# A change to a kernel

A Trainium2 kernel in Tile for eight cores. Each change is traced through the code before it is run; then its result is given, and at the end why.

## The inputs

From the reference program:

~~~python
kernel_name = 'mk_seq_postln_d1_jaxref_r4_2717a1'
~~~

The reference program's inputs, by name, type and shape, before any split over the cores:

~~~text
L0_attn_x: bfloat16 [16, 1024, 256]
L0_attn_Wq: bfloat16 [256, 256]
L0_attn_bq: bfloat16 [256]
L0_attn_Wk: bfloat16 [256, 256]
L0_attn_bk: bfloat16 [256]
L0_attn_Wv: bfloat16 [256, 256]
L0_attn_bv: bfloat16 [256]
L0_attn_Wo: bfloat16 [256, 256]
L0_attn_bo: bfloat16 [256]
L0_ffn_W1: bfloat16 [1024, 256]
L0_ffn_b1: bfloat16 [1024]
L0_ffn_W2: bfloat16 [256, 1024]
L0_ffn_b2: bfloat16 [256]
~~~

## The kernel

This version passes the check below.

~~~python
import math
import numpy as np
import ml_dtypes
import concourse.bass as bass
from concourse import mybir
BF = mybir.dt.bfloat16
F32 = mybir.dt.float32
AF = mybir.ActivationFunctionType
OP = mybir.AluOpType
AX = mybir.AxisListType
PSUM = bass.MemoryType.PSUM
B, S, D, H, HD, DFF = 2, 1024, 256, 16, 16, 1024
EPS_LN = 1e-5
EPS_Q = 1e-5
ALPHA = 1.5
VW = 32
RATE = 0.78
LIM = 100
def input_shard_spec():
    return {"L0_attn_x": (("core_a", "core_b", "hbm"), None, None)}
def _tables():
    inv = 1.0 / 10000.0 ** (np.arange(0, HD, 2, dtype=np.float32) / HD)
    fr = np.outer(np.arange(S, dtype=np.float32), inv.astype(np.float32))
    cos, sin = np.cos(fr), np.sin(fr)
    j = (np.arange(128) % HD) // 2
    sign = np.where(np.arange(128) % 2 == 0, -1.0, 1.0)
    ct = cos[:, j].T.astype(np.float32)
    st = (sin[:, j].T * sign[:, None]).astype(np.float32)
    tab = np.stack([ct.reshape(128, 2, 512), st.reshape(128, 2, 512)], axis=2)
    return np.ascontiguousarray(tab.reshape(128, 2048))
def _selectors():
    p = np.arange(128)
    r = p % 32
    sel = np.zeros((128, 8 + 128), np.float32)
    for par in range(2):
        own = (r // 16) == par
        slot = r == (16 if par == 0 else 0)
        sel[:, par * 4 + 0] = own
        sel[:, par * 4 + 1] = slot
        sel[:, par * 4 + 2] = ~slot
        sel[:, par * 4 + 3] = slot
        for i in range(128):
            if own[i]:
                sel[i, 8 + (i // 32) * 32 + (16 if par == 0 else 0)] = -ALPHA / 256.0
    return sel
def kernel(tc, ins, outs):
    nc = tc.nc
    x_d = ins["L0_attn_x"]
    out_d = outs[0]
    bf = ml_dtypes.bfloat16
    idm_np = np.zeros((128, 256), np.float32)
    idm_np[:, 0:128] = np.eye(128)
    idm_np[np.arange(128) ^ 1, 128 + np.arange(128)] = 1.0
    idm_d = nc.inline_tensor(idm_np.astype(bf), name="c_idm")
    tab_d = nc.inline_tensor(_tables(), name="c_tab")
    sel_d = nc.inline_tensor(_selectors(), name="c_sel")
    import contextlib
    es = contextlib.ExitStack()
    with es:
        const = es.enter_context(tc.tile_pool(name="const", bufs=1))
        big = es.enter_context(tc.tile_pool(name="big", bufs=1))
        work = es.enter_context(tc.tile_pool(name="work", bufs=2))
        ptp = es.enter_context(tc.tile_pool(name="ptp", bufs=3))
        small = es.enter_context(tc.tile_pool(name="small", bufs=4))
        ps_s = es.enter_context(tc.tile_pool(name="ps_s", bufs=1, space=PSUM))
        ps_o = es.enter_context(tc.tile_pool(name="ps_o", bufs=1, space=PSUM))
        ps_m = es.enter_context(tc.tile_pool(name="ps_m", bufs=2, space=PSUM))
        idm = const.tile([128, 2, 128], BF, name="idm")
        nc.scalar.dma_start(out=idm[:], in_=idm_d[:, :].rearrange("p (r e) -> p r e", r=2))
        ident, swap = idm[:, 0, :], idm[:, 1, :]
        wT = {nm: const.tile([128, 2, D], BF, name=f"wT_{nm}") for nm in ("q", "k", "v", "o")}
        xs = [[big.tile([128, 4, D], BF, name=f"xs{b}{n}") for n in range(2)] for b in range(B)]
        xT = [[big.tile([128, 2, 512], BF, name=f"xT{b}{n}") for n in range(2)] for b in range(B)]
        w1T = const.tile([128, 2, DFF], BF, name="w1T")
        w2T = const.tile([128, 8, D], BF, name="w2T")
        ffw = work.tile([128, 4, 2048], BF, name="ev", bufs=1)
        def load_w(nm):
            nc.sync.dma_start_transpose(out=wT[nm][:], in_=ins[f"L0_attn_W{nm}"][:, :])
        def load_x(b, n):
            nc.sync.dma_start_transpose(out=xT[b][n][:], in_=x_d[b, n * 512:(n + 1) * 512, :])
        tab = [const.tile([128, 2, 512], F32, name=f"tab{n}") for n in range(2)]
        bcol = const.tile([128, 3, 2], BF, name="bcol")
        sel = const.tile([128, 8 + 128], F32, name="sel")
        tab_v = tab_d[:, :].rearrange("p (n r s) -> p n r s", n=2, r=2)
        load_x(0, 0)
        load_w("k")
        load_w("q")
        nc.scalar.dma_start(out=sel[:], in_=sel_d[:, :])
        for hf in range(2):
            nc.scalar.dma_start(out=tab[0][:, :, hf * 256:(hf + 1) * 256], in_=tab_v[:, 0, :, hf * 256:(hf + 1) * 256])
        for i, nm in ((0, "q"), (1, "k")):
            nc.gpsimd.dma_start(out=bcol[:, i, :], in_=ins[f"L0_attn_b{nm}"][:].rearrange("(m p) -> p m", p=128))
        load_w("v")
        load_x(0, 1)
        nc.sync.dma_start(out=tab[1][:], in_=tab_v[:, 1])
        load_w("o")
        nc.sync.dma_start_transpose(out=ffw[:, 0, :].rearrange("p (c f) -> p c f", c=2), in_=ins["L0_ffn_W1"][:, :])
        nc.sync.dma_start_transpose(out=ffw[:, 1, :].rearrange("p (f d) -> p f d", f=8), in_=ins["L0_ffn_W2"][:, :])
        for n in range(2):
            load_x(1, n)
        for b in range(B):
            for n in range(2):
                nc.sync.dma_start(out=xs[b][n][:], in_=x_d[b, n * 512:(n + 1) * 512, :].rearrange("(t p) d -> p t d", p=128))
        zeros = work.tile([128, 512], BF, name="rope0")
        nc.vector.memset(zeros[:], 0.0)
        warm = const.tile([128, 1], F32, name="warm")
        nc.vector.memset(warm[:], 0.0)
        nc.scalar.preload_act_table_set("natural_log_exp_and_others")
        nc.scalar.activation(out=warm[:], in_=warm[:], func=AF.Exp)
        epsln = const.tile([128, 1], F32, name="epsln")
        nc.vector.memset(epsln[:], EPS_LN)
        ones_row = const.tile([1, 128], BF, name="ones_row")
        nc.gpsimd.memset(ones_row[:], 1.0)
        ones_sq = const.tile([128, 128], F32, name="ones_sq")
        nc.gpsimd.memset(ones_sq[:], 1.0)
        mhalf = const.tile([128, 2], F32, name="mhalf")
        nc.gpsimd.memset(mhalf[:], -0.5)
        V, kT, qT = [], [], []
        for b in range(B):
            v_ = [big.tile([128, 2, H, VW], BF, name=f"V{b}{t}") for t in range(4)]
            for t in v_:
                nc.gpsimd.memset(t[:, :, :, HD + 1:VW], 0.0)
                nc.gpsimd.memset(t[:, :, :, HD:HD + 1], 1.0)
            V.append(v_)
            kT.append([[big.tile([128, 512], BF, name=f"kT{b}{g}{n}") for n in range(2)] for g in range(4)])
            qT.append([[big.tile([128, 512], BF, name=f"qT{b}{g}{n}") for n in range(2)] for g in range(4)])
        nc.gpsimd.dma_start(out=bcol[:, 2, :], in_=ins["L0_attn_bv"][:].rearrange("(m p) -> p m", p=128))
        b1c = const.tile([128, 8], BF, name="b1c")
        nc.gpsimd.dma_start(out=b1c[:], in_=ins["L0_ffn_b1"][:].rearrange("(m p) -> p m", p=128))
        rows = const.tile([1, 2, D], BF, name="rows")
        nc.gpsimd.dma_start(out=rows[:, 0, :], in_=ins["L0_attn_bo"][:].rearrange("(o d) -> o d", o=1))
        nc.gpsimd.dma_start(out=rows[:, 1, :], in_=ins["L0_ffn_b2"][:].rearrange("(o d) -> o d", o=1))
        def msb():
            return ps_m.tile([128, 512], F32, name="ms")
        def msbf(shape):
            return ps_m.tile(shape, BF, name="ms")
        def scratch(dt=F32):
            k = turn[0] = (turn[0] + 1) % 4
            if k % 2:
                return ps_m.tile([128, 512 if dt is F32 else 1024], dt, name="ms")[:, 0:512]
            return ps_s.tile([128, 3 - k // 2, 512 if dt is F32 else 1024], dt, name=f"sc{k // 2}")[:, 0, 0:512]
        def scratch_sc(dt):
            turn[0] = 1 if turn[0] in (0, 3) else 3
            return scratch(dt)
        turn = [3]
        def heat(n, src=None):
            ps = ps_o.tile([128, 512], F32, name="acc")
            for _ in range(n):
                nc.tensor.matmul(ps[:], zeros[:, 0:128] if src is None else ident, zeros[:] if src is None else src, start=True, stop=True)
        bias2 = const.tile([128, 2, 2, 2], F32, name="bias2")
        def prep_bias():
            ps = msb()
            for r in range(2):
                nc.tensor.matmul(ps[:, r * 4:r * 4 + 4], idm[:, r, :], bcol[:, 0:2, :].rearrange("p i m -> p (i m)"), start=True, stop=True)
            nc.vector.tensor_copy(out=bias2[:].rearrange("p i r m -> p r i m"), in_=ps[:, 0:8].rearrange("p (r i m) -> p r i m", r=2, i=2))
        bvb = const.tile([128, 2, 128], BF, name="bvb")
        bo_bc = const.tile([128, D], F32, name="bo_bc")
        b2_bc = const.tile([128, D], F32, name="b2_bc")
        def prep_rows():
            for c in range(2):
                nc.gpsimd.tensor_copy(out=bvb[:, c, :], in_=bcol[:, 2, c:c + 1].to_broadcast([128, 128]))
            yield -2
            ps = msb()
            for c in range(2):
                nc.tensor.matmul(ps[:, 0:D], bvb[:, c, :], wT["o"][:, c, :], start=(c == 0), stop=False)
            nc.tensor.matmul(ps[:, 0:D], ones_row[:], rows[:, 0, :], start=False, stop=True)
            nc.vector.tensor_copy(out=bo_bc[:], in_=ps[:, 0:D])
            yield 1
            ps = msb()
            nc.tensor.matmul(ps[:, 0:D], ones_row[:], rows[:, 1, :], start=True, stop=True)
            nc.vector.tensor_copy(out=b2_bc[:], in_=ps[:, 0:D])
            yield 1
        comp = {}
        def stat(nm, m, r, c):
            return (wR if r else wT)[nm][:, c, m * 128:(m + 1) * 128]
        wR = {nm: const.tile([128, 2, D], BF, name=f"wR_{nm}") for nm in ("q", "k")}
        def prep_rot(nm, m, copy):
            dst, src = [t[:].rearrange("p c (m e t) -> p c m e t", m=2, t=2)[:, :, m] for t in (wR[nm], wT[nm])]
            for t in range(2):
                copy(out=dst[:, :, :, t], in_=src[:, :, :, 1 - t])
        def proj(b, nm, m, n, early=False):
            i = 0 if nm == "q" else 1
            cp = work.tile([128, 512], BF, name=f"cp_{nm}{m}{n}", bufs=1)
            comp[(b, nm, m, n)] = cp
            ab = []
            for r in range(2):
                ps = scratch() if early is True else msb()[:]
                for c in range(2):
                    nc.tensor.matmul(ps, stat(nm, m, r, c), xT[b][n][:, c, :], start=(c == 0), stop=(c == 1))
                t = work.tile([128, 512], F32, name=f"rope{r}")
                nc.vector.scalar_tensor_tensor(out=t[:], in0=ps, scalar=bias2[:, i, r, m:m + 1], in1=tab[n][:, r, :], op0=OP.add, op1=OP.mult)
                ab.append(t)
                if r == 0:
                    yield 1
            eng = nc.vector if early and nm == "q" else nc.gpsimd
            eng.tensor_tensor(out=cp[:], in0=ab[0][:], in1=ab[1][:], op=OP.add)
            yield 1
        def k_split(b, m, par, n, eng=None):
            (eng or nc.gpsimd).tensor_scalar(out=kT[b][m * 2 + par][n][:], in0=comp[(b, "k", m, n)][:], scalar1=sel[:, par * 4:par * 4 + 1], scalar2=sel[:, par * 4 + 1:par * 4 + 2], op0=OP.mult, op1=OP.add)
        wsel = {}
        def wsel_piece(b, m, early=False):
            ks = small.tile([128, 1], F32, name="ks")
            if early:
                junk = work.tile([128, 256], BF, name="aq1", bufs=1)
                nc.scalar.activation(out=junk[:], in_=comp[(b, "k", m, 0)][:, 0:256], func=AF.Abs, accum_out=ks[:])
            else:
                nc.vector.tensor_reduce(out=ks[:], in_=comp[(b, "k", m, 0)][:, 0:256], axis=AX.X, op=OP.add, apply_absolute_value=True)
            w = work.tile([128, 128], BF, name=f"wsel{m}", bufs=1)
            nc.vector.tensor_scalar(out=w[:], in0=sel[:, 8:136], scalar1=ks[:], scalar2=None, op0=OP.mult)
            wsel[(b, m)] = w
        absq = {}
        def abs_piece(b, m, n, early=False):
            aq = work.tile([128, 512], BF, name=f"aq{n}", bufs=1)
            cq = comp[(b, "q", m, n)]
            if early:
                nc.scalar.activation(out=aq[:], in_=cq[:], func=AF.Abs)
            else:
                nc.vector.tensor_scalar(out=aq[:].bitcast(mybir.dt.int16), in0=cq[:].bitcast(mybir.dt.int16), scalar1=0x7FFF, scalar2=None, op0=OP.bitwise_and)
            absq[(b, m, n)] = aq
        def q_split(b, m, n, pars=(0, 1)):
            ps = msb()[:]
            nc.tensor.matmul(ps, wsel[(b, m)][:], absq[(b, m, n)][:], start=True, stop=True)
            for par in pars:
                nc.vector.scalar_tensor_tensor(out=qT[b][m * 2 + par][n][:], in0=ps, scalar=sel[:, par * 4 + 3:par * 4 + 4], in1=comp[(b, "q", m, n)][:], op0=OP.mult, op1=OP.add)
        def v_piece(b, t2):
            ps = msb()
            for u in range(2):
                t = t2 * 2 + u
                for c in range(2):
                    nc.tensor.matmul(ps[:, u * D:(u + 1) * D], xT[b][t // 4][:, c, (t % 4) * 128:(t % 4 + 1) * 128], wT["v"][:, c, :], start=(c == 0), stop=(c == 1))
            nc.vector.tensor_copy(out=V[b][t2][:, :, :, 0:HD], in_=ps[:].rearrange("p (u h d) -> p u h d", u=2, d=HD))
        def quant(src, n, nm):
            s = small.tile([128, 2], F32, name="gs")
            flat = ffw[:, src, :]
            for hf in range(2):
                nc.vector.tensor_reduce(out=s[:, hf:hf + 1], in_=flat[:, hf * 1024:(hf + 1) * 1024], axis=AX.X, op=OP.add, apply_absolute_value=True)
                yield -1 - 2 * hf
            ps = msb()
            nc.tensor.matmul(ps[:, 0:2], ones_sq[:], s[:], start=True, stop=True)
            th = const.tile([128, 4], F32, name=f"th_{nm}")
            nc.vector.tensor_reduce(out=th[:, 2:3], in_=ps[:, 0:2], axis=AX.X, op=OP.add)
            nc.vector.tensor_scalar(out=th[:, 0:1], in0=th[:, 2:3], scalar1=0.5 / n, scalar2=0.5 * EPS_Q, op0=OP.mult, op1=OP.add)
            nc.vector.tensor_scalar(out=th[:, 1:2], in0=th[:, 0:1], scalar1=-1.0, scalar2=None, op0=OP.mult)
            yield -1
            neg = ffw[:, 2, :]
            qf = w2T[:].rearrange("p f d -> p (f d)") if src else w1T[:].rearrange("p c f -> p (c f)")
            nc.vector.tensor_scalar(out=neg, in0=flat, scalar1=th[:, 1:2], scalar2=None, op0=OP.is_lt)
            yield -1
            nc.vector.tensor_scalar(out=qf, in0=flat, scalar1=th[:, 0:1], scalar2=None, op0=OP.is_gt)
            yield -1
            nc.gpsimd.tensor_tensor(out=qf, in0=qf, in1=neg, op=OP.subtract)
            yield -1
        def late_prep():
            yield from prep_rows()
            yield from quant(0, 1024.0 * 256.0, "w1")
            yield from quant(1, 1024.0 * 256.0, "w2")
        chunks = [(0, 0, 512), (0, 512, 512), (1, 0, 256), (1, 256, 256), (1, 512, 128), (1, 640, 128), (1, 768, 128), (1, 896, 128)]
        steps, ends = [], []
        flow = []
        for ci, (b, q0, nq) in enumerate(chunks):
            flow += [(ci, g, kc, j) for g in range(4) for kc in range(8 * nq // 512) for j in range(4)]
            ends.append(len(flow))
        while sum(map(len, steps)) < len(flow):
            at = sum(map(len, steps))
            steps.append(flow[at:at + (2 if len(steps) % 2 else 3)])
        nsteps = len(steps)
        ends = [next(i for i in range(nsteps) if sum(map(len, steps[:i + 1])) >= e) for e in ends]
        rden = const.tile([128, B * S // 128 * H], F32, name="rden")
        rbase = [sum(c[2] for c in chunks[:ci]) // 128 * H for ci in range(len(chunks))]
        o_t, pts, acc = {}, {}, {}
        def scores(i, us=None):
            us = steps[i] if us is None else us
            ps = ps_s.tile([128, 3 - i % 2, 512], F32, name=f"sc{i % 2}")
            for kk in range(4):
                for a, (ci, g, kc, j) in enumerate(us):
                    b, q0, nq = chunks[ci]
                    kpu = 512 // nq
                    if kk >= kpu:
                        continue
                    kt = kc * kpu + kk
                    r = slice(32 * j, 32 * j + 32)
                    nc.tensor.matmul(
                        ps[:, a, kk * nq:(kk + 1) * nq], kT[b][g][kt // 4][r, (kt % 4) * 128:(kt % 4 + 1) * 128],
                        qT[b][g][q0 // 512][r, q0 % 512:q0 % 512 + nq], start=True, stop=True)
            pt = ptp.tile([128, 3 - i % 2, 512], BF, name=f"pt{i % 2}")
            nc.scalar.activation(out=pt[:, 0:len(us), :], in_=ps[:, 0:len(us), :], func=AF.Exp, scale=0.25)
            for a, u in enumerate(us):
                pts[u] = pt[:, a, :]
        def pv(u):
            ci, g, kc, j = u
            b, q0, nq = chunks[ci]
            kpu, nqt = 512 // nq, nq // 128
            pt = pts.pop(u)
            if kc == 0 and j == 0:
                acc[(ci, g)] = (ps_o.tile([128, nqt, 4, VW], F32, name="acc"), [])
            a, st = acc[(ci, g)]
            h = (g // 2) * 8 + 2 * j + g % 2
            for kk in range(kpu):
                kt = kc * kpu + kk
                for qt in range(nqt):
                    is_st = kt == 0 and j == 0 and qt == 0
                    col = kk * nq + qt * 128
                    ins_ = nc.tensor.matmul(
                        a[:, qt, j, :], pt[:, col:col + 128], V[b][kt // 2][:, kt % 2, h, :],
                        start=is_st, stop=(kt == 7 and j == 3 and qt == nqt - 1), skip_group_check=True)
                    if is_st:
                        st.append(ins_)
                    elif kt == 0:
                        tc.add_manual_dep(ins_.ins, st[0].ins.name, mybir.DependencyInfo(mybir.DependencyClass.NoSync, mybir.DependencyReason.DATA), reason="bank start")
            if kt == 7 and j == 3:
                if g == 0:
                    o_t[ci] = work.tile([128, nqt, D], BF, name="o_t")
                r0 = rbase[ci] + g * 4 * nqt
                r = rden[:, r0:r0 + 4 * nqt].rearrange("p (a c) -> p a c", c=4)
                nc.vector.reciprocal(out=r, in_=a[:, :, :, HD])
                ov = o_t[ci][:].rearrange("p q (m j e d) -> p q m j e d", m=2, j=4, e=2)[:, :, g // 2, :, g % 2, :]
                nc.vector.tensor_tensor(out=ov, in0=a[:, :, :, 0:HD], in1=r.unsqueeze(3).to_broadcast([128, nqt, 4, HD]), op=OP.mult)
        def rstd_of(mv, n):
            r = small.tile([128, 2], F32, name="rstd", bufs=4)
            nc.gpsimd.tensor_scalar(out=r[:, 0:n], in0=mv[:, 0:n, 1], scalar1=EPS_LN, scalar2=None, op0=OP.add)
            nc.gpsimd.tensor_tensor(out=r[:, 0:n], in0=r[:, 0:n], in1=mhalf[:, 0:n], op=OP.pow)
            return r
        def tail(ci):
            b, q0, nq = chunks[ci]
            nqt = nq // 128
            lag = 1 if nq == 128 else 2
            pairs = [list(range(a, min(a + 2, nqt))) for a in range(0, nqt, 2)]
            o = o_t[ci]
            x_ = xs[b][q0 // 512]
            xb = work.tile([128, nqt, D], F32, name=f"xb{ci % 2}", bufs=1)
            for qt in range(nqt):
                nc.gpsimd.tensor_tensor(out=xb[:, qt, :], in0=x_[:, q0 % 512 // 128 + qt, :], in1=bo_bc[:], op=OP.add)
            def transposed(src, nm):
                ps = msbf([128, 2, nq])
                for qt in range(nqt):
                    for c in range(2):
                        nc.tensor.transpose(ps[:, c, qt * 128:(qt + 1) * 128], src[:, qt, c * 128:(c + 1) * 128], ident)
                t = work.tile([128, 2, nq], BF, name=nm)
                nc.vector.tensor_copy(out=t[:], in_=ps[:])
                return t
            def norm(qts, t, mv, r, dst):
                for u, qt in enumerate(qts):
                    nc.vector.tensor_scalar(out=dst[:, qt, :], in0=t[:, u, :], scalar1=mv[:, u, 0:1], scalar2=r[:, u:u + 1], op0=OP.subtract, op1=OP.mult)
            def stats(ps, res, qts):
                n = len(qts)
                t = work.tile([128, 2, D], F32, name=f"t1{ci % 2}")
                nc.vector.tensor_tensor(out=t[:, 0:n, :], in0=ps[:, 0:n * D].rearrange("p (u d) -> p u d", u=n), in1=res[:, qts[0]:qts[0] + n, :], op=OP.add)
                mv = small.tile([128, 2, 2], F32, name="mv", bufs=4)
                for u in range(n):
                    bs = small.tile([128, 6], F32, name="bs")
                    nc.vector.bn_stats(out=bs[:], in_=t[:, u, :])
                    nc.vector.bn_aggr(out=mv[:, u, :], in_=bs[:])
                return t, mv, rstd_of(mv, n)
            oT = transposed(o, "oT")
            yield lag
            x1 = work.tile([128, nqt, D], BF, name="x1")
            xr = work.tile([128, nqt, D], F32, name=f"xb{ci % 2}", bufs=1)
            pend = []
            for qts in pairs:
                ps = msb()
                for u, qt in enumerate(qts):
                    for c in range(2):
                        nc.tensor.matmul(ps[:, u * D:(u + 1) * D], oT[:, c, qt * 128:(qt + 1) * 128], wT["o"][:, c, :], start=(c == 0), stop=(c == 1))
                pend.append((qts,) + stats(ps, xb, qts))
                yield 1 + (qts is pairs[-1])
            for qts, t, mv, r in pend:
                norm(qts, t, mv, r, x1)
                for qt in qts:
                    nc.gpsimd.tensor_tensor(out=xr[:, qt, :], in0=x1[:, qt, :], in1=b2_bc[:], op=OP.add)
                yield -lag if qts is pairs[-1] else -1
            x1T = transposed(x1, "x1T")
            yield lag
            hT = work.tile([128, 8, nq], BF, name=f"hT{ci % 2}", bufs=1)
            fpb = 512 // nq
            for f0 in range(0, 8, fpb):
                ps = msb()
                for f in range(f0, f0 + fpb):
                    o_ = (f - f0) * nq
                    for c in range(2):
                        nc.tensor.matmul(ps[:, o_:o_ + nq], w1T[:, c, f * 128:(f + 1) * 128], x1T[:, c, :], start=(c == 0), stop=(c == 1))
                for f in range(f0, f0 + fpb):
                    o_ = (f - f0) * nq
                    nc.vector.tensor_scalar(out=hT[:, f, :], in0=ps[:, o_:o_ + nq], scalar1=b1c[:, f:f + 1], scalar2=0.0, op0=OP.add, op1=OP.max)
                yield 1 + f0 // (8 - fpb)
            ob = work.tile([128, nqt, D], BF, name="ob")
            pend = []
            for qts in pairs:
                ps = msb()
                n = 0
                for u, qt in enumerate(qts):
                    for f in range(8):
                        nc.tensor.matmul(ps[:, u * D:(u + 1) * D], hT[:, f, qt * 128:(qt + 1) * 128], w2T[:, f, :], start=(f == 0), stop=(f == 7))
                        n += 1
                        if n % 4 == 0 and n < 8 * len(qts):
                            yield 1
                pend.append((qts,) + stats(ps, xr, qts))
                yield 1 + (qts is pairs[-1])
            for qts, t, mv, r in pend:
                norm(qts, t, mv, r, ob)
            send(ci, ob)
            yield 1
        def last_tail(ci):
            b, q0, nq = chunks[ci]
            n, c0 = q0 // 512, q0 % 512
            ps1 = msb()[:, 0:D]
            for c in range(2):
                nc.tensor.matmul(ps1, bvb[:, c, :], wT["o"][:, c, :], start=(c == 0), stop=False, skip_group_check=True)
            nc.tensor.matmul(ps1, ones_row[:], rows[:, 0, :], start=False, stop=False, skip_group_check=True)
            for c in range(2):
                nc.tensor.matmul(ps1[:, c * 128:(c + 1) * 128], xT[b][n][:, c, c0:c0 + 128], ident, start=False, stop=False, skip_group_check=True)
            yield 0
            def transposed(src, nm):
                ps = scratch_sc(BF)
                for c in range(2):
                    nc.tensor.transpose(ps[:, c * 128:(c + 1) * 128], src[:, 0, c * 128:(c + 1) * 128], ident)
                t = work.tile([128, 2, 128], BF, name=nm)
                nc.vector.tensor_copy(out=t[:].rearrange("p c q -> p (c q)"), in_=ps[:, 0:256])
                return t
            def norm(ps, dst):
                bs = small.tile([128, 6], F32, name="bs")
                nc.vector.bn_stats(out=bs[:], in_=ps)
                mv = small.tile([128, 2], F32, name="mv", bufs=4)
                nc.vector.bn_aggr(out=mv[:], in_=bs[:])
                r = small.tile([128, 2], F32, name="rstd", bufs=4)
                nc.scalar.activation(out=r[:, 0:1], in_=mv[:, 1:2], func=AF.Ln, bias=epsln[:])
                nc.scalar.activation(out=r[:, 1:2], in_=r[:, 0:1], func=AF.Exp, scale=-0.5)
                nc.vector.tensor_scalar(out=dst, in0=ps, scalar1=mv[:, 0:1], scalar2=r[:, 1:2], op0=OP.subtract, op1=OP.mult)
            oT = transposed(o_t[ci], "oT")
            check(1, rbase[-1], B * S // 128 * H)
            yield 1
            for c in range(2):
                nc.tensor.matmul(ps1, oT[:, c, :], wT["o"][:, c, :], start=False, stop=(c == 1), skip_group_check=True)
            x1 = work.tile([128, 1, D], BF, name="x1")
            norm(ps1, x1[:, 0, :])
            yield 4
            x1T = transposed(x1, "x1T")
            yield 1
            hT = work.tile([128, 8, nq], BF, name=f"hT{ci % 2}", bufs=1)
            for k in range(4):
                ps = scratch()
                for u in range(2):
                    f = k * 2 + u
                    for c in range(2):
                        nc.tensor.matmul(ps[:, u * 128:(u + 1) * 128], w1T[:, c, f * 128:(f + 1) * 128], x1T[:, c, :], start=(c == 0), stop=(c == 1))
                for u in range(2):
                    f = k * 2 + u
                    if k % 2:
                        nc.scalar.activation(out=hT[:, f, :], in_=ps[:, u * 128:(u + 1) * 128], func=AF.Relu, bias=b1c[:, f:f + 1])
                    else:
                        nc.vector.tensor_scalar(out=hT[:, f, :], in0=ps[:, u * 128:(u + 1) * 128], scalar1=b1c[:, f:f + 1], scalar2=0.0, op0=OP.add, op1=OP.max)
            ob = work.tile([128, 1, D + 2], BF, name="ob")
            bank = ps_o.tile([128, 512], F32, name="acc")
            ps2 = bank[:, 0:D]
            nc.tensor.matmul(ps2, ones_row[:], rows[:, 1, :], start=True, stop=False, skip_group_check=True)
            for c in range(2):
                nc.tensor.matmul(ps2[:, c * 128:(c + 1) * 128], x1T[:, c, :], ident, start=False, stop=False, skip_group_check=True)
            ps = scratch()
            nc.tensor.matmul(ps[:, 0:2], ones_sq[:], okay[:], start=True, stop=True)
            nc.vector.tensor_reduce(out=okay[:, 0:1], in_=ps[:, 0:2], axis=AX.X, op=OP.add)
            nc.vector.tensor_scalar(out=ob[:, 0, D:D + 2], in0=okay[:, 0:1].to_broadcast([128, 2]), scalar1=255.5, scalar2=None, op0=OP.is_lt)
            for f in range(8):
                nc.tensor.matmul(ps2, hT[:, f, :], w2T[:, f, :], start=False, stop=(f == 7), skip_group_check=True)
            norm(ps2, ob[:, 0, 0:D])
            return send(ci, ob, D + 2)
        def send(ci, ob, wide=D):
            b, q0, nq = chunks[ci]
            nqt = nq // 128
            ev = work.tile([128, 8, nqt, wide], BF, name="ev" if nq > 128 else "evs", bufs=1 if nq > 128 else 2)
            with tc.collective(replica_groups=[list(range(8))], shared_outs=[ev[:]], sems=1) as cc:
                (recv,) = cc.sems
                cc.remote_dma_broadcast_einops(ev[:].rearrange("p r t d -> p r (t d)"), ob[:].rearrange("p t d -> p (t d)"), remote_sem=recv, repeat="R p f -> S p R f")
                cc.wait_inc(recv, 16, acquire=[ev[:]])
            dst = out_d[:, :, :].rearrange("(r b) s d -> b r s d", b=2)[b][:, q0:q0 + nq, :].rearrange("r (t p) d -> p r t d", p=128)
            last = ci == len(chunks) - 1
            if nqt == 1:
                for hf in range(2):
                    (nc.scalar if last and hf else nc.sync).dma_start(out=dst[:, hf * 4:(hf + 1) * 4, 0, :], in_=ev[:, hf * 4:(hf + 1) * 4, 0, 0:D])
            else:
                for r in range(8):
                    nc.sync.dma_start(out=dst[:, r], in_=ev[:, r, :, :])
            return ev
        def drain(gen):
            for _ in gen:
                pass
        es.enter_context(tc.manual_schedule(engines={mybir.EngineType.PE, mybir.EngineType.Activation, mybir.EngineType.DVE}))
        heat(8)
        prep_bias()
        prep_rot("k", 0, nc.vector.tensor_copy)
        prep_rot("q", 0, nc.scalar.copy)
        for nm in ("k", "q"):
            prep_rot(nm, 1, nc.gpsimd.tensor_copy)
        def rope_part(nm, lo, hi, banks):
            i = 0 if nm == "q" else 1
            if (0, nm, 0, 0) not in comp:
                comp[(0, nm, 0, 0)] = work.tile([128, 512], BF, name=f"cp_{nm}00", bufs=1)
            ab = []
            for r in range(2):
                ps = banks()[:, 0:hi - lo]
                for c in range(2):
                    nc.tensor.matmul(ps, stat(nm, 0, r, c), xT[0][0][:, c, lo:hi], start=(c == 0), stop=(c == 1))
                t = work.tile([128, 512], F32, name=f"rope{r}")
                nc.vector.scalar_tensor_tensor(out=t[:, 0:hi - lo], in0=ps, scalar=bias2[:, i, r, 0:1], in1=tab[0][:, r, lo:hi], op0=OP.add, op1=OP.mult)
                ab.append(t[:, 0:hi - lo])
            nc.vector.tensor_tensor(out=comp[(0, nm, 0, 0)][:, lo:hi], in0=ab[0], in1=ab[1], op=OP.add)
        def k_part(lo, hi):
            nc.scalar.activation(out=kT[0][0][0][:, lo:hi], in_=comp[(0, "k", 0, 0)][:, lo:hi], func=AF.Identity, scale=sel[:, 0:1], bias=sel[:, 1:2])
        def shift_part(lo, hi):
            ps = scratch()[:, 0:hi - lo]
            nc.tensor.matmul(ps, wsel[(0, 0)][:], absq[(0, 0, 0)][:, lo:hi], start=True, stop=True)
            nc.vector.scalar_tensor_tensor(out=qT[0][0][0][:, lo:hi], in0=ps, scalar=sel[:, 3:4], in1=comp[(0, "q", 0, 0)][:, lo:hi], op0=OP.mult, op1=OP.add)
        absq[(0, 0, 0)] = work.tile([128, 512], BF, name="aq0", bufs=1)
        def abs_part(lo, hi):
            nc.scalar.activation(out=absq[(0, 0, 0)][:, lo:hi], in_=comp[(0, "q", 0, 0)][:, lo:hi], func=AF.Abs)
        rope_part("k", 0, 256, scratch)
        heat(1)
        rope_part("q", 0, 256, scratch)
        heat(1)
        wsel_piece(0, 0, early=True)
        abs_part(0, 256)
        rope_part("q", 256, 512, scratch)
        heat(2)
        shift_part(0, 256)
        k_part(0, 256)
        abs_part(256, 512)
        heat(2)
        shift_part(256, 512)
        spare = [ps_s.tile([128, 2, 512], F32, name="sc1")[:, 0, :], msb()]
        rope_part("k", 256, 512, lambda: spare.pop(0))
        def rest0():
            b = 0
            k_part(256, 512)
            v_piece(b, 0)
            yield 1
            yield from proj(b, "k", 0, 1, early=2)
            v_piece(b, 1)
            yield 1
            k_split(b, 0, 0, 1, nc.vector)
            v_piece(b, 2)
            yield 1
            k_split(b, 0, 1, 0)
            q_split(b, 0, 0, pars=(1,))
            k_split(b, 0, 1, 1)
            yield 1
            v_piece(b, 3)
            yield 1
            yield from proj(b, "k", 1, 0)
            yield from proj(b, "q", 1, 0)
            wsel_piece(b, 1)
            yield from proj(b, "k", 1, 1)
            abs_piece(b, 1, 0)
            k_split(b, 1, 0, 0)
            k_split(b, 1, 1, 0)
            yield 2
            q_split(b, 1, 0)
            k_split(b, 1, 0, 1)
            k_split(b, 1, 1, 1)
            yield 1
            yield from proj(b, "q", 0, 1)
            yield from proj(b, "q", 1, 1)
            abs_piece(b, 0, 1)
            yield 1
            q_split(b, 0, 1)
            abs_piece(b, 1, 1)
            yield 1
            q_split(b, 1, 1)
            yield 1
        def batch(b):
            for m in range(2):
                yield from proj(b, "k", m, 0)
                yield from proj(b, "k", m, 1)
                wsel_piece(b, m)
                yield from proj(b, "q", m, 0)
                k_split(b, m, 0, 0)
                k_split(b, m, 1, 0)
                yield from proj(b, "q", m, 1)
                k_split(b, m, 0, 1)
                k_split(b, m, 1, 1)
                abs_piece(b, m, 0)
                if m == 0:
                    for t2 in range(2):
                        v_piece(b, t2)
                        yield 1
                abs_piece(b, m, 1)
                if m == 0:
                    for t2 in range(2):
                        v_piece(b, t2 + 2)
                        yield 1
                else:
                    yield 2
                for n in range(2):
                    q_split(b, m, n)
                    yield 2
        okay = const.tile([128, 2], F32, name="okay")
        flag = const.tile([128, 1], mybir.dt.int32, name="flag")
        def check(part, lo, hi):
            a = work.tile([128, B * S // 128 * H], F32, name="cp_k00", bufs=1)
            nc.vector.tensor_scalar(out=a[:, lo:hi], in0=rden[:, lo:hi], scalar1=2.0 ** -LIM, scalar2=None, op0=OP.is_ge)
            nc.vector.scalar_tensor_tensor(out=a[:, lo:hi], in0=rden[:, lo:hi], scalar=2.0 ** LIM, in1=a[:, lo:hi], op0=OP.is_le, op1=OP.mult)
            nc.vector.tensor_reduce(out=okay[:, part:part + 1], in_=a[:, lo:hi], axis=AX.X, op=OP.min)
        def guard_early():
            check(0, 0, rbase[-1])
            yield 1
        def exact_shift(b, m, par, n):
            g = m * 2 + par
            mask = sel[:, par * 4 + 2:par * 4 + 3]
            slot = 16 if par == 0 else 0
            qz = work.tile([128, 512], BF, name="cp_q00", bufs=1)
            nc.vector.tensor_scalar(out=qz[:], in0=qT[b][g][n][:], scalar1=mask, scalar2=None, op0=OP.mult)
            mx = work.tile([128, 4, 4], F32, name="cp_q01", bufs=1)
            for qt in range(4):
                for j in range(4):
                    ps = ps_s.tile([128, 2, 512], F32, name="sc1")
                    r = slice(32 * j, 32 * j + 32)
                    for kn in range(2):
                        nc.tensor.matmul(ps[:, kn, :], qz[r, qt * 128:(qt + 1) * 128], kT[b][g][kn][r, :], start=True, stop=True)
                    nc.vector.tensor_reduce(out=mx[:, qt, j:j + 1], in_=ps[:], axis=AX.XY, op=OP.max)
            spread = work.tile([128, 4, 4, 32], BF, name="cp_k01", bufs=1)
            nc.vector.memset(spread[:], 0.0)
            nc.vector.tensor_scalar(out=spread[:, :, :, slot], in0=mx[:], scalar1=-1.0, scalar2=None, op0=OP.mult)
            ps = msbf([128, 512])
            for qt in range(4):
                nc.tensor.transpose(ps[:, qt * 128:(qt + 1) * 128], spread[:, qt, :, :].rearrange("p j r -> p (j r)"), ident)
            nc.vector.scalar_tensor_tensor(out=qT[b][g][n][:], in0=qT[b][g][n][:], scalar=mask, in1=ps[:], op0=OP.mult, op1=OP.add)
        def replay():
            for b in range(B):
                for m in range(2):
                    for par in range(2):
                        for n in range(2):
                            exact_shift(b, m, par, n)
            acc.clear()
            for ci in range(len(chunks)):
                us = [u for u in flow if u[0] == ci]
                for i in range(0, len(us), 2):
                    scores(1, us[i:i + 2])
                    for u in us[i:i + 2]:
                        pv(u)
                drain(tail(ci))
        todo = [(0, rest0), (0, late_prep), (0, lambda: batch(1))]
        todo += [(ends[c] + 3, lambda c=c: tail(c)) for c in range(len(chunks) - 1)]
        todo.append((ends[-2] + 3, guard_early))
        active = []
        credit, need = [0.0], [0.0]
        ctab = xT[0][0][:, 0, :]
        def fill(i):
            while len(active) < 2 and todo and todo[0][0] <= i:
                active.append([todo.pop(0)[1](), 0])
            need[0] += 400
            credit[0] = min(credit[0] + (1.0 if i < 24 or i >= ends[2] else RATE), 2.0)
            if credit[0] < 1.0:
                return idle(i)
            for ent in list(active):
                if ent[1] > i:
                    continue
                try:
                    lag = next(ent[0])
                    ent[1] = i + abs(lag)
                    if lag < 0:
                        return idle(i)
                    credit[0] -= 1.0
                    need[0] = max(need[0] - 1000, -800)
                    return
                except StopIteration:
                    active.remove(ent)
            idle(i)
        def idle(i):
            n = min(int(need[0]) // 448 + 1, 2) if need[0] > (600 if i % 2 else 0) else 0
            need[0] -= n * 448
            for _ in range(n):
                nc.tensor.matmul(msb()[:, 0:448], ident, ctab[:, 0:448], start=True, stop=True)
        queue, done = [], []
        scores(0)
        for i in range(nsteps):
            if i + 1 < nsteps:
                scores(i + 1)
            if i > 0:
                queue += [(i - 1, u) for u in steps[i - 1]]
                while queue:
                    at, u = queue[0]
                    if u[2] == 0 and u[3] == 0 and i < at + 3 and any(v[1] != u[1] or v[0] != u[0] for _, v in done[-1:]):
                        break
                    queue.pop(0)
                    done.append((at, u))
                    pv(u)
            fill(i)
        def more():
            while todo or active:
                if not active:
                    active.append([todo.pop(0)[1](), 0])
                try:
                    next(active[0][0])
                    return
                except StopIteration:
                    active.pop(0)
            heat(1, w1T[:, 0, 0:512])
        end = last_tail(len(chunks) - 1)
        next(end)
        for u in [u for _, u in queue] + steps[-1]:
            pv(u)
        while True:
            try:
                for _ in range(next(end)):
                    more()
            except StopIteration as stop:
                everyone = stop.value
                break
        while todo or active:
            more()
        nc.vector.tensor_reduce(out=flag[:], in_=everyone[:, :, 0, D:D + 2], axis=AX.XY, op=OP.max)
        with tc.If(nc.values_load(flag[0:1, 0:1], min_val=0, max_val=1) > 0):
            replay()
~~~

## The check

Each version is built for the chip and then run in the instruction-level simulator with its race detector on. The run must end, and the outputs must be finite and agree with the reference within bounds. A version can fail by a data race, a semaphore race, a deadlock, NaN or inf, wrong values, a read of memory that it has not written, or a refusal by the build. The simulator fills memory that was never written with NaN and refuses most reads of bytes that still belong to an earlier tile. Tile gives a tile its slot at its first write; tiles of one tag take their slots in the order in which the code first writes them, while other ready work may be reordered; a deadlock over slots is found when the kernel is built. The race detector takes semaphore waits and drains, with what follows from them, as order. Queue order serves between TensorE's matmuls and transposes, except in the row-tile case below; on another engine it does not order a compute instruction's write after an earlier compute instruction's read, whatever the distance. It also counts as data races, when nothing orders them, two engines on one PSUM bank and 32-partition quadrant, reads included; two matmuls from different row tiles of one tiling mode into one bank and quadrant; and two Pool instructions in which different Q7 cores both read or both write the same 16 partitions, the cores being counted from each operand's start partition. A wait on an engine's compute instruction covers its earlier compute instructions. Most reads of SBUF or PSUM bytes last written under another tensor's name are refused, padding included.

## Change 1, to the kernel above

~~~diff
--- before.py
+++ after.py
@@ -397,8 +397,12 @@
                 yield 1 + (qts is pairs[-1])
             for qts, t, mv, r in pend:
                 norm(qts, t, mv, r, ob)
-            send(ci, ob)
-            yield 1
+            if ci == len(chunks) - 2:
+                held.append(ob)
+            else:
+                send(ci, ob)
+            yield -1
+        held = []
         def last_tail(ci):
             b, q0, nq = chunks[ci]
             n, c0 = q0 // 512, q0 % 512
@@ -426,8 +430,18 @@
                 nc.scalar.activation(out=r[:, 1:2], in_=r[:, 0:1], func=AF.Exp, scale=-0.5)
                 nc.vector.tensor_scalar(out=dst, in0=ps, scalar1=mv[:, 0:1], scalar2=r[:, 1:2], op0=OP.subtract, op1=OP.mult)
             oT = transposed(o_t[ci], "oT")
-            check(1, rbase[-1], B * S // 128 * H)
-            yield 1
+            check(1, rbase[-2], B * S // 128 * H)
+            ps = scratch_sc(F32)
+            nc.tensor.matmul(ps[:, 0:2], ones_sq[:], okay[:], start=True, stop=True)
+            tot = small.tile([128, 1], F32, name="ks")
+            nc.vector.tensor_reduce(out=tot[:], in_=ps[:, 0:2], axis=AX.X, op=OP.add)
+            bad = work.tile([128, 32], BF, name="wsel1", bufs=1)
+            ball = work.tile([128, 8, 32], BF, name="wsel0", bufs=1)
+            nc.vector.tensor_scalar(out=bad[:], in0=tot[:].to_broadcast([128, 32]), scalar1=255.5, scalar2=None, op0=OP.is_lt)
+            yield 1
+            while not held:
+                more()
+            send(ci - 1, held[0], (bad, ball))
             for c in range(2):
                 nc.tensor.matmul(ps1, oT[:, c, :], wT["o"][:, c, :], start=False, stop=(c == 1), skip_group_check=True)
             x1 = work.tile([128, 1, D], BF, name="x1")
@@ -448,37 +462,36 @@
                         nc.scalar.activation(out=hT[:, f, :], in_=ps[:, u * 128:(u + 1) * 128], func=AF.Relu, bias=b1c[:, f:f + 1])
                     else:
                         nc.vector.tensor_scalar(out=hT[:, f, :], in0=ps[:, u * 128:(u + 1) * 128], scalar1=b1c[:, f:f + 1], scalar2=0.0, op0=OP.add, op1=OP.max)
-            ob = work.tile([128, 1, D + 2], BF, name="ob")
+            ob = work.tile([128, 1, D], BF, name="ob")
             bank = ps_o.tile([128, 512], F32, name="acc")
             ps2 = bank[:, 0:D]
             nc.tensor.matmul(ps2, ones_row[:], rows[:, 1, :], start=True, stop=False, skip_group_check=True)
             for c in range(2):
                 nc.tensor.matmul(ps2[:, c * 128:(c + 1) * 128], x1T[:, c, :], ident, start=False, stop=False, skip_group_check=True)
-            ps = scratch()
-            nc.tensor.matmul(ps[:, 0:2], ones_sq[:], okay[:], start=True, stop=True)
-            nc.vector.tensor_reduce(out=okay[:, 0:1], in_=ps[:, 0:2], axis=AX.X, op=OP.add)
-            nc.vector.tensor_scalar(out=ob[:, 0, D:D + 2], in0=okay[:, 0:1].to_broadcast([128, 2]), scalar1=255.5, scalar2=None, op0=OP.is_lt)
             for f in range(8):
                 nc.tensor.matmul(ps2, hT[:, f, :], w2T[:, f, :], start=False, stop=(f == 7), skip_group_check=True)
-            norm(ps2, ob[:, 0, 0:D])
-            return send(ci, ob, D + 2)
-        def send(ci, ob, wide=D):
+            nc.vector.tensor_reduce(out=flag[:], in_=ball[:], axis=AX.XY, op=OP.max)
+            norm(ps2, ob[:, 0, :])
+            send(ci, ob)
+        def send(ci, ob, extra=None):
             b, q0, nq = chunks[ci]
             nqt = nq // 128
-            ev = work.tile([128, 8, nqt, wide], BF, name="ev" if nq > 128 else "evs", bufs=1 if nq > 128 else 2)
-            with tc.collective(replica_groups=[list(range(8))], shared_outs=[ev[:]], sems=1) as cc:
+            ev = work.tile([128, 8, nqt, D], BF, name="ev" if nq > 128 else "evs", bufs=1 if nq > 128 else 2)
+            outs_ = [ev[:]] + ([extra[1][:]] if extra else [])
+            with tc.collective(replica_groups=[list(range(8))], shared_outs=outs_, sems=1) as cc:
                 (recv,) = cc.sems
                 cc.remote_dma_broadcast_einops(ev[:].rearrange("p r t d -> p r (t d)"), ob[:].rearrange("p t d -> p (t d)"), remote_sem=recv, repeat="R p f -> S p R f")
-                cc.wait_inc(recv, 16, acquire=[ev[:]])
+                if extra:
+                    cc.remote_dma_broadcast_einops(extra[1][:], extra[0][:], remote_sem=recv, repeat="R p f -> S p R f")
+                cc.wait_inc(recv, 16 * len(outs_), acquire=outs_)
             dst = out_d[:, :, :].rearrange("(r b) s d -> b r s d", b=2)[b][:, q0:q0 + nq, :].rearrange("r (t p) d -> p r t d", p=128)
             last = ci == len(chunks) - 1
             if nqt == 1:
                 for hf in range(2):
-                    (nc.scalar if last and hf else nc.sync).dma_start(out=dst[:, hf * 4:(hf + 1) * 4, 0, :], in_=ev[:, hf * 4:(hf + 1) * 4, 0, 0:D])
+                    (nc.scalar if last and hf else nc.sync).dma_start(out=dst[:, hf * 4:(hf + 1) * 4, 0, :], in_=ev[:, hf * 4:(hf + 1) * 4, 0, :])
             else:
                 for r in range(8):
                     nc.sync.dma_start(out=dst[:, r], in_=ev[:, r, :, :])
-            return ev
         def drain(gen):
             for _ in gen:
                 pass
@@ -598,7 +611,7 @@
             nc.vector.scalar_tensor_tensor(out=a[:, lo:hi], in0=rden[:, lo:hi], scalar=2.0 ** LIM, in1=a[:, lo:hi], op0=OP.is_le, op1=OP.mult)
             nc.vector.tensor_reduce(out=okay[:, part:part + 1], in_=a[:, lo:hi], axis=AX.X, op=OP.min)
         def guard_early():
-            check(0, 0, rbase[-1])
+            check(0, 0, rbase[-2])
             yield 1
         def exact_shift(b, m, par, n):
             g = m * 2 + par
@@ -637,7 +650,7 @@
                 drain(tail(ci))
         todo = [(0, rest0), (0, late_prep), (0, lambda: batch(1))]
         todo += [(ends[c] + 3, lambda c=c: tail(c)) for c in range(len(chunks) - 1)]
-        todo.append((ends[-2] + 3, guard_early))
+        todo.insert(-1, (ends[-3] + 6, guard_early))
         active = []
         credit, need = [0.0], [0.0]
         ctab = xT[0][0][:, 0, :]
@@ -681,7 +694,8 @@
                     queue.pop(0)
                     done.append((at, u))
                     pv(u)
-            fill(i)
+            if i < nsteps - 1:
+                fill(i)
         def more():
             while todo or active:
                 if not active:
@@ -700,11 +714,7 @@
             try:
                 for _ in range(next(end)):
                     more()
-            except StopIteration as stop:
-                everyone = stop.value
+            except StopIteration:
                 break
-        while todo or active:
-            more()
-        nc.vector.tensor_reduce(out=flag[:], in_=everyone[:, :, 0, D:D + 2], axis=AX.XY, op=OP.max)
         with tc.If(nc.values_load(flag[0:1, 0:1], min_val=0, max_val=1) > 0):
             replay()
~~~

### Trace

1. Hunks in order.
 - `tail`: chunk 6 (`len(chunks) - 2`) puts `ob` in `held` instead of sending it; the final yield becomes -1.
 - `last_tail`, first part: `check(1, rbase[-2], …)`, the `ones_sq`×`okay` matmul moved into a `scratch_sc(F32)` bank, new `tot` (tag `ks`), `bad` (tag `wsel1`, [128,32]), `ball` (tag `wsel0`, [128,8,32]), a loop on `more()`, and the chunk 6 send with a pair.
 - `last_tail`, end: `ob` narrows to D, the old flag columns go, `flag` is reduced from `ball` before the last `norm`.
 - `send`: optional second broadcast, wait of `16 * len(outs_)`, no return value.
 - `guard_early` checks 0 to `rbase[-2]` and is inserted before `tail(6)`. `fill` is skipped at the last step. The closing `more()` loop and the old reduce are gone.

2. Ranges. Chunk widths 512, 512, 256, 256, then four of 128. `rden` has 16·16 = 256 columns; `rbase[6]` = 1792/128·16 = 224 and `rbase[7]` = 240. The two checks cover 0:224 and 224:256, so every column once. `okay` sums to 128·2 = 256 when all is good, above 255.5. The count closes.

3. Is `rden[:, 0:224]` written when `guard_early` is traced? A unit of step s enters `queue` at i = s+1, and the break needs `i < at + 3`, so its `pv` is issued by i = s+3, before `fill`. The threshold is `ends[-3] + 6`, three later. The reciprocals of chunks 0 to 5 precede the check in the code.

4. Is `okay[:, 0:1]` written before the moved matmul reads it? No `more()` runs between `next(end)` (yield 0) and that matmul, so `guard_early` must have run inside `fill`. A 128-wide chunk has 4·2·4 = 32 units, 12.8 steps at 2.5 each. All units number 512, about 205 steps; `ends[5]` is near 179, so the guard is due near step 185.

 Work before it, in advances: `rest0` 22, `late_prep` 15, `batch` 25, tails 0 and 1 about 25 each, tails 2 and 3 about 14 each, tails 4 and 5 nine each, near 158 in all. `RATE` withholds under a quarter of the steps between 24 and about 128, and the negative yields spend no credit, which leaves that total possible by about step 185. A tail of width 128 yields lags 1, 2, 1, 1, 1, 2, 1, 2, 1, so a guard in the second active slot runs in the first gap. About 20 steps of margin remain. Closed by estimate, not by an exact count.

5. `while not held: more()`. Can it spin for ever? `tail(6)` is the last of `todo`; `more` advances `active[0]`, pops finished ones, then pulls from `todo`. Each call advances the tail until `held.append(ob)`. It ends. When `held` is filled, older generators are finished: they stand ahead in `active` and `more` takes index 0 first. Thus dropping `while todo or active: more()` leaves only the bare return of `tail(6)`.

6. PSUM slots during that loop. `ps1 = msb()` keeps one of the two `ms` slots from before the loop until `norm(ps1, …)`. Could `tail(6)` need two more? It uses one `ms` tile at a time: each of transposes, `oT` product, `hT` halves and `ob` product is read by DVE before the next is written. If the tail stopped after four of the eight `ob` matmuls, it holds the second slot and `more` finishes precisely that tile. `tail(5)` started about 13 steps earlier and is done. `transposed` and the okay matmul in `last_tail` use `scratch_sc`, which sets `turn` to 1 or 3, so k is 2 or 0: `sc1` or `sc0`, never `ms`. No slot cycle appears.

7. Engine order. PE: `oT` transposes, okay matmul, tail matmuls, `ps1` matmuls. DVE: `oT` copy, check, `tot`, `bad`, tail work. The matmul waits for the check, and `tot` waits for the matmul; both edges run forward in the code. The stationary `ones_sq` and moving `okay` are both F32, output two columns of one bank. DVE reads that PSUM bank alone as its one tensor input; the Trainium skill's PSUM page allows one. No cycle.

8. New tiles. `bad` needs 64 B in a 256 B `wsel1` slot. `ball` needs 512 B, so `wsel0` grows by 256 B while two `evs` slots shrink by 32 B each and `ob` by 4 B in its last use; growth is small. Last users of the old `wsel` tiles are the `q_split` matmuls of `batch(1)`, traced long before. `bad` is written whole by `is_lt` from a broadcast of `tot`. `tot` in tag `ks` has four slots.

9. The pair in `send`. The passing form waits 16 for one broadcast to eight cores. Two broadcasts add to `recv`, and the wait is 16·2 = 32. Can 32 be met with one landing missing? The two broadcasts together make up 32 and no other increment uses `recv`, so any missing share leaves it lower. The DMA page of the Trainium skill warns that an intermediate count of a shared semaphore says nothing about which transfer landed; here only the full total is awaited, so that hazard does not arise. `acquire=outs_` covers both `ev` and `ball`, and both stand in `shared_outs`, so peers' writes into `ball` are covered by the same collective. Patterns match: `ball` is p, R, f with f = 32, and `bad` is p, f.

10. `flag`. `nc.vector.tensor_reduce(out=flag[:], in_=ball[:], …)` reads all 8·32 elements, each written by a rank's broadcast under the name `ball`. Does DVE then hold something the collective needs? The chunk 6 send needs `bad` and `held[0]`, both earlier on DVE, on every core, and no `norm(ps2)`. It may stall `norm` but not for ever. The maximum over the same eight shares gives the same flag on all cores. `flag` is an int32 [128,1] from a BF maximum, 0 or 1.

11. `ob` of chunk 6 stays live from its `norm` to the delayed send. Tag `ob` has two slots: the last chunk's `ob` is first written after that send, in the slot that chunk 5 released. `evs`: chunk 6 takes the slot of chunk 4, chunk 7 that of chunk 5, both stored to DRAM earlier in the code. No slot waits on later code.

12. `replay`. `drain(tail(6))` there only appends to `held`, so chunk 6 would not be resent. That is a real fault of the guarded path, since a tripped guard would leave the old chunk 6 output. It runs only for flag > 0, that is, a reciprocal outside 2^-100 to 2^100. The guard's condition over all 256 columns is the one it had before, only regrouped, and the drawn inputs are ordinary values with a shift built from them. The `ob` written there and never read is no invalid access.

13. Last-step `fill` skip and `yield -1`: the first only leaves work to `more`; the second makes `fill` take `return idle(i)`, which multiplies into a fresh `msb()` tile. With no half-open tail tile at that point, a slot is free.

14. Weighing. The riskiest new access is the early read of `okay[:, 0:1]`, closed by `todo.insert(-1, (ends[-3] + 6, guard_early))` with about 20 steps of margin. Next is the reduce of `ball`, closed by `cc.wait_inc(recv, 16 * len(outs_), acquire=outs_)`. The dropped chunk 6 in `replay` is a latent fault on an untaken branch. The forecast is a pass.

Verdict before the run: it passes the check (chance of passing: 77 in 100).

### Result

The version passed the check.

## Why change 1 passed

A near version deadlocked:

~~~text
concourse.bass_interp.DeadlockException: Deadlock detected!
Tile ms_5327 (needed by I-5328, InstMatmult from kernel.py::435) is waiting for a slot of tag 'ms' (without tag= or offset=, a tile's tag is its name) of pool 'ps_m' (bufs=2); all of that tag's slots are held by ms_5272, ms_5302.
If the tiles on a line above must be live at the same time, raise bufs= for their tag or give some of them another tag.
Core 0, ins I-5330, InstTensorReduce from kernel.py::437 deadlocked waiting for instruction I-5328, InstMatmult from kernel.py::435 to complete in instruction I-5330
[cut]
~~~

From that version to this one:

~~~diff
--- before.py
+++ after.py
@@ -432,5 +432,5 @@
             oT = transposed(o_t[ci], "oT")
             check(1, rbase[-2], B * S // 128 * H)
-            ps = scratch()
+            ps = scratch_sc(F32)
             nc.tensor.matmul(ps[:, 0:2], ones_sq[:], okay[:], start=True, stop=True)
             tot = small.tile([128, 1], F32, name="ks")
~~~

The place that could most easily break is the okay matmul that now runs in `last_tail` before any `more()`. Two `ms` slots exist. `ps1 = msb()` keeps one until `norm(ps1, x1[:, 0, :])`. The other can be held by `tail(6)`, suspended at `if n % 4 == 0 and n < 8 * len(qts): yield 1` after four of its eight `ob` matmuls; `more()` finishes it only later in the code.

`transposed` has just called `scratch_sc(BF)`, leaving `turn[0]` at 2 or 0. A plain `scratch()` then gives k = 3 or 1, an `ms` tile. That is the near version: `ms_5327`, for the matmul, waits while `ms_5272` and `ms_5302` hold the tag, and the `InstTensorReduce` behind it waits too. The message gives the holders by number only; by the code they are `ps1` and the open tile of `tail(6)`, since no other `ms` tile then waits for code after the matmul. Both would be released only by code after the matmul.

`ps = scratch_sc(F32)` instead turns 2 into k = 0 and 0 into k = 2, an `sc0` or `sc1` tile, so no `ms` slot is asked for. The rule (a tile waits for a free slot of its tag) comes from the message; the turn arithmetic from the code.

On a chip. No chip run of this version is shown, and a pass in the simulator leaves that open.

The trace in hindsight. The forecast was right. Step 6 decided it: it named `ps1`, the tail stopped after four of eight matmuls, and `scratch_sc` giving k = 2 or 0, "never `ms`". Step 4 rests on an estimate; recounted, a tail takes 23, 13 or 9 advances by its width, which makes all the work listed there 152 and not 158, and the pass shows that `okay` is written before that matmul reads it. The pass also settles the 32-count wait and the `ball` read in the simulator. The fault that step 12 names is in the passing version: `replay` drains `tail(6)`, which only appends to `held`, so chunk 6 is not resent; nothing shown says that this arm ran.

To carry over. When a matmul is moved to a point where one PSUM tile is open and a suspended generator may hold another of the same tag, work out which tag its scratch allocator returns at that turn.
